# A change to a kernel

A Trainium2 kernel in raw Bass. Each change is traced through the code before it is run; then its result is given, and at the end why.

## The inputs

From the reference program:

~~~python
kernel_name = 'mk_sandwich_d1_jaxref_r4_c14b80'
_drawn_inputs = setup_inputs
def setup_inputs(seed: int=0):
    np.random.seed(seed)
    _w = jnp.asarray
    def _L0_attn_setup():
        import jax, jax.numpy as jnp
        import numpy as np
        D_MODEL = 256
        N_HEADS = 16
        HEAD_DIM = D_MODEL // N_HEADS
        MAX_LEN = 512
        BATCH = 2
        SEQ = 512
        key = jax.random.key(seed)
        ks = jax.random.split(key, 10)
        s = 1.0 / np.sqrt(D_MODEL)
        inp = {'x': jax.random.normal(ks[0], (BATCH, SEQ, D_MODEL), dtype=jnp.float32), 'Wq': jax.random.uniform(ks[1], (D_MODEL, D_MODEL), jnp.float32, -s, s), 'bq': jax.random.uniform(ks[2], (D_MODEL,), jnp.float32, -s, s), 'Wk': jax.random.uniform(ks[3], (D_MODEL, D_MODEL), jnp.float32, -s, s), 'bk': jax.random.uniform(ks[4], (D_MODEL,), jnp.float32, -s, s), 'Wv': jax.random.uniform(ks[5], (D_MODEL, D_MODEL), jnp.float32, -s, s), 'bv': jax.random.uniform(ks[6], (D_MODEL,), jnp.float32, -s, s), 'Wo': jax.random.uniform(ks[7], (D_MODEL, D_MODEL), jnp.float32, -s, s), 'bo': jax.random.uniform(ks[8], (D_MODEL,), jnp.float32, -s, s), 'rel_emb': jax.random.normal(ks[9], (MAX_LEN * 2 - 1, HEAD_DIM), dtype=jnp.float32)}
        return inp
    _L0_attn_in = _L0_attn_setup()
    def _L0_ffn_setup():
        import jax, jax.numpy as jnp
        import numpy as np
        B, S, D = (8, 1024, 256)
        E, R, K = (6, 16, 2)
        key = jax.random.key(seed)
        ks = jax.random.split(key, 9)
        sc = 0.02
        return {'x': jax.random.normal(ks[0], (B, S, D), jnp.float32), 'base_W': jax.random.normal(ks[1], (D, D), jnp.float32) * sc, 'base_b': jax.random.normal(ks[2], (D,), jnp.float32) * sc, 'shared_A': jax.random.normal(ks[3], (R, D), jnp.float32) * sc, 'shared_B': jax.random.normal(ks[4], (D, R), jnp.float32) * sc, 'routed_A': jax.random.normal(ks[5], (E, R, D), jnp.float32) * sc, 'routed_B': jax.random.normal(ks[6], (E, D, R), jnp.float32) * sc, 'router_W': jax.random.normal(ks[7], (E, D), jnp.float32) * sc, 'router_b': jax.random.normal(ks[8], (E,), jnp.float32) * sc}
    _L0_ffn_in = _L0_ffn_setup()
    _d = {'L0_attn_x': _L0_attn_in['x'], 'L0_attn_Wq': _L0_attn_in['Wq'], 'L0_attn_bq': _L0_attn_in['bq'], 'L0_attn_Wk': _L0_attn_in['Wk'], 'L0_attn_bk': _L0_attn_in['bk'], 'L0_attn_Wv': _L0_attn_in['Wv'], 'L0_attn_bv': _L0_attn_in['bv'], 'L0_attn_Wo': _L0_attn_in['Wo'], 'L0_attn_bo': _L0_attn_in['bo'], 'L0_attn_rel_emb': _L0_attn_in['rel_emb'], 'L0_ffn_base_W': _L0_ffn_in['base_W'], 'L0_ffn_base_b': _L0_ffn_in['base_b'], 'L0_ffn_shared_A': _L0_ffn_in['shared_A'], 'L0_ffn_shared_B': _L0_ffn_in['shared_B'], 'L0_ffn_routed_A': _L0_ffn_in['routed_A'], 'L0_ffn_routed_B': _L0_ffn_in['routed_B'], 'L0_ffn_router_W': _L0_ffn_in['router_W'], 'L0_ffn_router_b': _L0_ffn_in['router_b']}
    _x0 = _d['L0_attn_x']
    _d['L0_attn_x'] = jax.random.normal(jax.random.fold_in(jax.random.key(seed), 1), (16, 1024, 256), dtype=_x0.dtype)
    del _x0
    return _d
def setup_inputs(seed=0):
    import zlib
    import numpy as np
    out = dict(_drawn_inputs(seed))
    spreads = {}
    factors = {}
    for name, (base, spread) in spreads.items():
        noise = np.random.default_rng([zlib.crc32(name.encode()), seed]).standard_normal(out[name].shape)
        drawn = base * np.exp(spread * noise) if base else spread * noise
        out[name] = jnp.asarray(drawn.astype(out[name].dtype))
    for name, factor in factors.items():
        out[name] = (out[name] * factor).astype(out[name].dtype)
    return out
~~~

## The kernel

This version passes the check below. Parts that the changes do not touch are left out, as marked.

~~~python
from contextlib import ExitStack
import numpy as np
import concourse.bass as bass
from concourse import mybir
B, L, D = 16, 1024, 256
H, HD = 16, 16
MAX_LEN = 512
NREL = 2 * MAX_LEN - 1
E, R = 6, 16
P = 128
NT = B * L // P
TPB = L // P
JC = L // P
NJP = JC // 2
# ... lines 15 to 24 stand in the diff
EPS = 1e-5
NBUF = 3
def buffer(t, g):
    return (t * NG + g) % NBUF
def sandwich_kernel(nc, x, wqT, bq, wkT, bk, wvT, bv, woT, bo, relT, baseT, base_b,
                    shAT, shBT, roAT, roBT, rtT, rtb, out):
    f32, f16 = mybir.dt.float32, mybir.dt.float16
    ALU = mybir.AluOpType
    ACT = mybir.ActivationFunctionType
    AX = mybir.AxisListType
# ... lines 35 to 41 stand in the diff
            return ctx.enter_context(nc.sbuf_tensor(name, shape, dt))
        def sem(name):
            return ctx.enter_context(nc.semaphore(name))
# ... lines 45 to 53 stand in the diff
        one = sb("one", [P, 1])
        w_q = sb("w_q", [P, 2, D])
        w_k = sb("w_k", [P, 2, D])
        w_v = sb("w_v", [P, 2, D])
# ... lines 58 to 61 left out
        w_q2 = sb("w_q2", [P, 2, 2, D], f16)
        w_k2 = sb("w_k2", [P, 2, 2, D], f16)
        w_v2 = sb("w_v2", [P, 2, 2, D], f16)
        w_o2 = sb("w_o2", [P, 2, 2, D], f16)
        w_base2 = sb("w_base2", [P, 2, 2, D], f16)
        w_a2 = sb("w_a2", [P, 2, 2, NH], f16)
        w_b2 = sb("w_b2", [NA, 2, D], f16)
# ... lines 69 to 71 left out
        b_base = sb("b_base", [P, D])
        b_rt = sb("b_rt", [P, E])
        relf = sb("relf", [HD, NREL])
        tf = sb("tf", [HD, NU + 1])
# ... lines 76 to 88 stand in the diff
        parts = sb("parts", [P, NJP, H, 17])
        nmt = sb("nmt", [P, NJP, H])
        nmin = sb("nmin", [P, H])
        dm = sb("dm", [P, NJP, H])
        wst = sb("wst", [P, NJP, H])
        wp = sb("wp", [P, NJP, H, 17])
        osum = sb("osum", [P, H, 17])
        rden = sb("rden", [P, H])
        o = sb("o", [P, H, HD])
        oT = sb("oT", [P, 2, P])
        oT2 = sb("oT2", [P, 2, 2, P], f16)
# ... lines 100 to 102 left out
        xT2 = sb("xT2", [P, 2, 2, P], f16)
# ... lines 104 to 109 left out
        qkh = sb("qkh", [P, 4, P], f16)
        qkl = sb("qkl", [P, 4, P], f16)
# ... lines 112 to 121 left out
        x1T2 = sb("x1T2", [P, 2, 2, P], f16)
# ... lines 123 to 153 left out
        hT2 = sb("hT2", [NA, 2, P], f16)
        osum2 = sb("osum2", [P, 2, H, 17])
        y20 = sb("y20", [P, D])
        y2 = sb("y2", [P, D])
        y2n = sb("y2n", [P, D])
        res = sb("res", [P, D])
# ... lines 160 to 168 stand in the diff
        s_tsplit = sem("s_tsplit")
        s_tst = sem("s_tst")
        s_tws = sem("s_tws")
        s_tw = [sem(f"s_tw{j}") for j in range(NJP)]
        s_ks = [sem(f"s_ks{j}") for j in range(NJP)]
        s_vs = [sem(f"s_vs{j}") for j in range(NJP)]
        s_raw = sem("s_raw")
        s_mask = sem("s_mask")
        s_scores = sem("s_scores")
        s_rmax = sem("s_rmax")
        s_maxT = sem("s_maxT")
        s_nm = sem("s_nm")
        s_shift = sem("s_shift")
        s_exp = sem("s_exp")
        s_pv = sem("s_pv")
        s_ot = sem("s_ot")
        s_ott = sem("s_ott")
        s_part = sem("s_part")
        s_dm = sem("s_dm")
        s_wst = sem("s_wst")
        s_wp = sem("s_wp")
# ... lines 190 to 195 left out
        s_nmtp = sem("s_nmtp")
        s_nmt = sem("s_nmt")
# ... lines 198 to 211 left out
        s_hw = sem("s_hw")
        s_hTp = sem("s_hTp")
# ... lines 214 to 225 left out
        s_xT = sem("s_xT")
        s_qkp = sem("s_qkp")
        s_qkf = sem("s_qkf")
# ... lines 229 to 231 left out
        s_vf = sem("s_vf")
        s_v = sem("s_v")
        s_vst = sem("s_vst")
        s_nmr = sem("s_nmr")
# ... lines 236 to 246 left out
        def batch_of(t):
            return t // TPB
        assert (NT - 2) % NBUF == 0
        def passes(eng, tile):
            tile(-TPB, 0, att=False, proj=True, a=False, b=False)
            with eng.Fori(1, TPB) as n:
                tile(n - TPB, n, att=False, proj=True, a=False, b=False)
            tile(0, TPB, att=True, proj=True, a=False, b=False, ph=0)
            tile(1, TPB + 1, att=True, proj=True, a=True, b=False, ph=1)
            with nc.Fori(2, NT, NBUF, engines=(eng.engine,), hint_back_edge=True) as t:
                for k in range(NBUF):
                    tile(t + k, t + (k + TPB), att=True, proj=True, a=True, b=True, ph=(2 + k) % NBUF)
            tile(NT, None, att=False, proj=False, a=True, b=True, ph=NT % NBUF)
            tile(NT + 1, None, att=False, proj=False, a=False, b=True)
        @block.sync
        def _(sp):
            def const(dst, src):
                sp.dma_start(dst, src).then_inc(s_const, 16)
            def two(a):
                return a.rearrange("(c p) n -> p c n", p=P)
            sp.sem_inc(s_out, 16)
            const(relf[:, :], relT)
            for dst, src in ((w_q, wqT), (w_k, wkT), (w_v, wvT), (w_o, woT), (w_base, baseT)):
                const(dst[:, :, :], two(src))
# ... lines 271 to 278 left out
            for dst, src in ((b_v, bv), (b_o, bo), (b_base, base_b), (b_rt, rtb)):
                const(dst[:, :], src.rearrange("(a n) -> a n", a=1).to_broadcast((P, src.shape[0])))
            const(xin[:, :], x[0:P, :])
            assert N_CONST == 16 * 20
            sp.wait_ge(s_xn, 1)
            sp.dma_start(xin[:, :], x[P:2 * P, :]).then_inc(s_x, 16)
            sp.wait_ge(s_tsplit, 2)
# ... lines 286 to 315 stand in the diff
                sp.dma_start(vs[:, 2 * jp:2 * jp + 2, :, :].rearrange("p c h d -> p c (h d)"),
                             src.rearrange("c p f -> p c f")).then_inc(s_vs[jp], 16)
            def after(sem, value):
                sp.wait_ge(sem, value)
                sp.sem_inc(s_step, 1)
            def tile(b, it, att, proj, a, bb, new=False, last=False, end=False, wrap=False, first=False):
                t = b * TPB + it
                n = t + TPB
                if att:
                    if not first:
                        after(s_scores, t * NG)
                        load_window(it, NJP - 1)
                        if new:
                            after(s_qkst, n * 64)
                            load_keys(b, NJP - 1)
                    after(s_mask, t * NI + NI)
                    if last:
# ... lines 333 to 335 left out
                if a:
                    after(s_x1, t - 1)
                    row = (t - 1) * P
                    sp.dma_start(xr[:, :], x[row:row + P, :] if isinstance(row, int)
                                 else x[bass.ds(row, P), :]).then_inc(s_xr, 16)
                if new:
                    after(s_pv, t * NJP)
                    after(s_vst, n * 16)
                    load_values(b, NJP - 1)
                if att and not end:
                    nit = 0 if last else it + 1
                    after(s_scores, t * NG + NI)
                    load_window(nit, 0)
                    if last:
                        load_keys(b + 1, 0)
                if proj:
                    after(s_xn, n + 2)
                    row = it * P if wrap else (n + 2) * P
                    sp.dma_start(xin[:, :], x[row:row + P, :] if isinstance(row, int)
                                 else x[bass.ds(row, P), :]).then_inc(s_x, 16)
                if last and not end:
                    after(s_pv, t * NJP + 1)
                    load_values(b + 1, 0)
                if att and not end:
                    after(s_scores, t * NG + 2 * NI)
# ... lines 361 to 363 left out
                if proj:
                    after(s_qks, n + 1)
                    for part, src in ((0, qkh), (1, qkl)):
                        for sel in range(2):
                            dst = qk_s[part, sel, b + 1].rearrange("(c p) t -> p c t", p=P)
                            sp.dma_start(dst[:, :, it * P:it * P + P] if isinstance(it, int)
                                         else dst[:, :, bass.ds(it * P, P)],
                                         src[:, 2 * sel:2 * sel + 2, :]).then_inc(s_qkst, 16)
# ... lines 372 to 379 left out
                if proj:
                    after(s_v, n + 1)
                    dst = v_s[n] if isinstance(n, int) else v_s[bass.ds(n, 1)].rearrange("a p f -> (a p) f")
                    sp.dma_start(dst, vpad[:, :, :].rearrange("p h d -> p (h d)")).then_inc(s_vst, 16)
# ... lines 384 to 386 left out
                if bb:
                    after(s_res, t - 1)
                    row = (t - 2) * P
                    sp.dma_start(out[row:row + P, :] if isinstance(row, int)
                                 else out[bass.ds(row, P), :], res[:, :]).then_inc(s_out, 16)
            tile(-1, 0, False, True, False, False)
            with sp.Fori(1, TPB) as it:
                tile(-1, it, False, True, False, False)
            for jp in range(NJP):
                load_window(0, jp)
            sp.wait_ge(s_qkst, TPB * 64)
            load_raw(0, 0)
            load_keys(0, 0)
            sp.wait_ge(s_vst, TPB * 16)
            load_values(0, 0)
            for jp in range(1, NJP):
# ... lines 403 to 406 left out
            with sp.Fori(2, TPB - 1) as it:
                tile(0, it, True, True, True, True)
            tile(0, TPB - 1, True, True, True, True, last=True)
            def batch(b, wrap=False, turn=False, end=False):
                tile(b, 0, True, True, True, True, new=True, wrap=wrap)
                with sp.Fori(1, TPB - 1 - turn) as it:
# ... lines 413 to 415 left out
                tile(b, TPB - 1, True, True, True, True, last=True, end=end, wrap=wrap or turn)
            with sp.Fori(1, B - 2) as b:
# ... lines 418 to 422 left out
            sp.wait_ge(s_out, NT * 16 + 16)
            sp.wait_ge(s_x, (NT + TPB + 1) * 16)
            sp.wait_ge(s_qkst, (NT + TPB) * 64)
            sp.wait_ge(s_vst, (NT + TPB) * 16)
        @block.gpsimd
        def _(pool):
            g = nc.gpsimd
            g.memset(ident[:, :], 1.0)
# ... lines 431 to 446 stand in the diff
                                channel_multiplier=mult)
# ... lines 448 to 475 stand in the diff
                return g.tensor_tensor(dst[:, :], ve[:, :], mhalf[:, :], ALU.pow)
            def split(two, whole, inc):
                g.tensor_tensor(two[0], whole, ones_like(whole), ALU.mult)
                pool.drain()
                g.tensor_tensor(two[1], whole, two[0], ALU.subtract).then_inc(inc, 1)
            def ones_like(x):
                return one[0:x.shape[0], :].to_broadcast(tuple(x.shape))
            def flat(x):
                return x.rearrange("p c i -> p (c i)")
            def tile(t, n, att, proj, a, b, ph=None):
                if att:
                    if isinstance(t, int) and t == 0:
                        pool.wait_ge(s_raw, 96)
                        for i in range(NI - 1):
                            mask(i)
                    pool.wait_ge(s_scores, t * NG)
                    mask(NI - 1)
# ... lines 493 to 496 left out
                if proj:
                    pool.wait_ge(s_xT, n + 1)
# ... lines 499 to 501 left out
                if a:
                    pool.wait_ge(s_wst, t)
                    pool.wait_ge(s_part, t * NJP)
                    g.tensor_tensor(wp[:, :, :, :].rearrange("p j h d -> p (j h) d"),
                                    parts[:, :, :, :].rearrange("p j h d -> p (j h) d"),
                                    wst[:, :, :].rearrange("p j (h a) -> p (j h) a", a=1)
                                    .to_broadcast((P, NJP * H, 17)), ALU.mult).then_inc(s_wp, 1)
                    pool.drain()
# ... lines 510 to 513 left out
                    pool.drain()
                    g.tensor_tensor(osum[:, :, :].rearrange("p h d -> p (h d)"), o2[:, 0:n2 // 2],
                                    o2[:, n2 // 2:n2], ALU.add).then_inc(s_osum, 1)
                if proj:
                    pool.wait_ge(s_qkf, n + 1)
                    g.tensor_tensor(qkb[:, :, :], qkf[:, :, :],
                                    b_qk[:, :].rearrange("p (e a) -> p e a", a=1).to_broadcast((P, 4, P)), ALU.add)
                    pool.drain()
# ... lines 522 to 526 left out
                if proj:
                    pool.wait_ge(s_vst, n * 16)
                    pool.wait_ge(s_vf, n + 1)
                    g.tensor_tensor(vpad[:, :, 0:HD], vf[:, :].rearrange("p (h d) -> p h d", d=HD),
                                    b_v[:, :].rearrange("p (h d) -> p h d", d=HD), ALU.add).then_inc(s_v, 1)
# ... lines 532 to 550 left out
                if att:
                    pool.wait_ge(s_raw, t * 96 + 192)
                    pool.wait_ge(s_scores, t * NG + NG - NI + 1)
# ... lines 554 to 557 left out
                if att:
                    for i in range(1, NI - 1):
                        pool.wait_ge(s_scores, t * NG + NG - NI + i + 1)
# ... lines 561 to 568 left out
        @block.tensor
        def _(pe):
            mm = nc.tensor.matmul
# ... lines 572 to 603 stand in the diff
                    for c in range(2):
                        for q in range(4):
                            h = 4 * col + q
                            last = mm(pw[32 * q:32 * q + 32, col * P:(col + 1) * P], vs[:, 2 * jp + c, h, :],
                                      prob[:, jp % 2, c, h, :], start=(c == 0), stop=(c == 1))
                return last
            def transpose_parts(stage):
                pe.wait_ge(s_ot, stage + 1)
                for col in range(4):
                    last = nc.tensor.transpose(pw[:, col * P:(col + 1) * P], ot[:, col, :], ident[:, :])
                last.then_inc(s_ott, 1)
            def transpose2(dst, src):
                for c in range(2):
                    last = nc.tensor.transpose(dst[:, c * P:(c + 1) * P], src[:, c * P:(c + 1) * P],
                                               ident[:, :])
                return last
            def product(dst, *pairs):
                steps = [(lhs(i), rhs(j)) for lhs, rhs in pairs for i, j in ((0, 0), (0, 1), (1, 0))]
                for m, (lhs, rhs) in enumerate(steps):
                    last = mm(dst, lhs, rhs, start=(m == 0), stop=(m == len(steps) - 1))
# ... lines 624 to 636 stand in the diff
                if g == 3 and b:
# ... lines 638 to 644 stand in the diff
                if g == 11 and a:
                    pe.wait_ge(s_oT2, t)
                    product(p_t, *both(oT2, w_o2)).then_inc(s_wo, 1)
                    return s_y0, t
                if g == 10 and b:
                    pe.wait_ge(s_hw, t - 1)
                    nc.tensor.transpose(p_n[0:NA, :], hw[:, :], ident[:, :]).then_inc(s_hTp, 1)
                    return s_hT, t - 1
                if g == 12 and b:
                    pe.wait_ge(s_hT2, t - 1)
                    product(p_t, *both(x1T2, w_base2), (lambda i: hT2[:, i, :], lambda j: w_b2[:, j, :]))\
                        .then_inc(s_y2p, 1)
                    return s_y20, t - 1
# ... lines 658 to 679 stand in the diff
                    if jp == 0:
                        pe.wait_ge(s_xn, n + 1)
                        transpose2(pw[:, 0:2 * P], xn).then_inc(s_xTp, 1)
                    elif jp == 1:
                        pe.wait_ge(s_xT2, n + 1)
                        for m, w in enumerate((w_q2, w_k2)):
                            for e in range(2):
                                last = product(pw[:, (2 * m + e) * P:(2 * m + e + 1) * P],
                                               *both(w, xT2, slice(e * P, (e + 1) * P)))
                        last.then_inc(s_qkp, 1)
# ... lines 690 to 726 stand in the diff
            A = nc.scalar.activation
            act.wait_ge(s_const, N_CONST)
            act.wait_ge(s_cdve, 1)
            def copy(dst, src):
                return A(dst, src, ACT.Copy)
            def exp(g, buf, count, free):
                jp, i = divmod(g, NI)
                act.wait_ge(s_shift, count)
                if not (isinstance(free, int) and free <= 0):
                    act.wait_ge(s_pv, free)
                A(prob[:, jp % 2, :, :, i * IW:(i + 1) * IW],
# ... lines 738 to 757 stand in the diff
                        act.wait_ge(s_hp, t - 1)
                        copy(hf[:, :], p_t[:, 0:NH]).then_inc(s_hf, 1)
                    if g == 10 and b:
                        act.wait_ge(s_hTp, t - 1)
                        copy(hT[:, :], p_n[0:NA, :]).then_inc(s_hT, 1)
                    if g == 11 and a:
                        act.wait_ge(s_wo, t)
                        copy(y0[:, :], p_t).then_inc(s_y0, 1)
# ... lines 766 to 801 stand in the diff
        def _(dve):
            v = nc.vector
            def stats(st, mv, src):
                v.bn_stats(st[:, :], src)
                dve.drain()
                return v.bn_aggr(mv[:, :], st[:, :])
            def normal(dst, src, mv, rs):
                return v.tensor_scalar(dst, src, mv[:, 0:1], rs[:, 0:1], ALU.subtract, ALU.mult)
            dve.wait_ge(s_const, N_CONST)
            stats(st0, mv0, xin[:, :]).then_inc(s_mv0, 1)
            v.tensor_scalar(w_k[:, :, :], w_k[:, :, :], HD ** -0.5, None, ALU.mult)
            v.tensor_scalar(b_qk[:, 2:4], b_qk[:, 2:4], HD ** -0.5, None, ALU.mult)
            dve.drain()
# ... lines 815 to 818 left out
            dve.drain()
# ... lines 820 to 827 left out
            v.tensor_copy(tf[:, 1 + MAX_LEN + NREL:NU + 1],
                          relf[:, NREL - 1:NREL].to_broadcast((HD, NU - MAX_LEN - NREL)))
            dve.drain()
            v.tensor_copy(th[:, :], tf[:, :]).then_inc(s_tsplit, 1)
# ... lines 832 to 837 stand in the diff
                                axis=AX.X, op=ALU.max, apply_transpose=True).then_inc(s_rmax, 1)
# ... lines 839 to 852 stand in the diff
                    dve.drain()
                    v.tensor_tensor(dm[:, :, :], nmin[:, :].rearrange("p (a h) -> p a h", a=1)
                                    .to_broadcast((P, NJP, H)), nmt[:, :, :], ALU.subtract).then_inc(s_dm, 1)
                if g == 2 and proj:
                    dve.wait_ge(s_x, (n + 1) * 16)
                    stats(st0, mv0, xin[:, :]).then_inc(s_mv0, 1)
                if g == 3 and proj:
# ... lines 860 to 862 left out
                if g == 4 and b:
                    dve.wait_ge(s_hf, t - 1)
                    v.tensor_tensor(lg[:, :], hf[:, NA:NH], b_rt[:, :], ALU.add)
                    dve.drain()
                    v.tensor_reduce(nlm[:, :], lg[:, :], axis=AX.X, op=ALU.max, negate=True).then_inc(s_lg, 1)
                if g == 5 and b:
                    dve.wait_ge(s_eg, t - 1)
                    v.reciprocal(rg[:, :], gsum[:, :])
                    dve.drain()
                    v.tensor_scalar(gate[:, :], eg[:, :], rg[:, 0:1], None, ALU.mult)
                    ge = gate[:, :].rearrange("p (e a) -> p e a", a=1).to_broadcast((P, E, E))
                    gf = gate[:, :].rearrange("p (a f) -> p a f", a=1).to_broadcast((P, E, E))
                    dve.drain()
                    v.tensor_tensor(ceq[:, :, :], gf, ge, ALU.is_equal)
                    v.tensor_tensor(cgt[:, :, :], gf, ge, ALU.is_gt)
                if g == 6 and b:
                    dve.drain()
                    v.tensor_tensor(ceqt[:, :, :], ceq[:, :, :], tri[:, :, :], ALU.mult)
                    dve.drain()
# ... lines 882 to 888 stand in the diff
                    v.tensor_tensor(o[:, :, :], osum[:, :, 0:HD], rden[:, :].rearrange("p (h a) -> p h a", a=1)
                                    .to_broadcast((P, H, HD)), ALU.mult).then_inc(s_o, 1)
                if g == 7 and b:
                    dve.drain()
                    v.scalar_tensor_tensor(out=sw[:, :], in0=rank[:, :], scalar=2.0, in1=gate[:, :],
                                           op0=ALU.is_lt, op1=ALU.mult)
                    v.tensor_copy(hw[:, 0:R], hf[:, 0:R])
                if g == 8 and b:
                    dve.drain()
                    v.tensor_reduce(ssum[:, :], sw[:, :], axis=AX.X, op=ALU.add)
                    dve.drain()
                    v.tensor_scalar(ssume[:, :], ssum[:, :], 1e-6, None, ALU.add)
                if g == 9 and b:
                    dve.drain()
                    v.reciprocal(rss[:, :], ssume[:, :])
                    dve.drain()
                    v.tensor_scalar(swn[:, :], sw[:, :], rss[:, 0:1], None, ALU.mult)
                    dve.drain()
                    v.tensor_tensor(hw[:, R:NA].rearrange("p (e r) -> p e r", r=R),
                                    hf[:, R:NA].rearrange("p (e r) -> p e r", r=R),
                                    swn[:, :].rearrange("p (e a) -> p e a", a=1).to_broadcast((P, E, R)),
                                    ALU.mult).then_inc(s_hw, 1)
# ... lines 911 to 924 left out
                    normal(y2n[:, :], y2[:, :], mv3, rs3).then_inc(s_y2n, 1)
                if g == 15 and a:
                    dve.wait_ge(s_rs2, t)
# ... lines 928 to 937 stand in the diff
    import concourse.bacc as bacc
    from concourse.bass_utils import run_bass_kernel_spmd
    def a(name):
        return np.asarray(inputs[name])
    laid = {
        "x": a("L0_attn_x").reshape(B * L, D),
# ... lines 944 to 956 left out
    for name, array in laid.items():
        arrays[name] = np.ascontiguousarray(array)
        aps[name] = nc.dram_tensor(name, arrays[name].shape, mybir.dt.from_np(arrays[name].dtype),
                                   kind="ExternalInput").ap()
    out = nc.dram_tensor("out", (B * L, D), mybir.dt.float32, kind="ExternalOutput").ap()
    sandwich_kernel(nc, out=out, **aps)
    r = run_bass_kernel_spmd(nc, [arrays], core_ids=[0])
    return r.results[0]["out"].reshape(B, L, D)
~~~

## The check

Each version is built for the chip and then run in the instruction-level simulator with its race detector on. The run must end, and the outputs must be finite and agree with the reference within bounds. A version can fail by a data race, a semaphore race, a deadlock, NaN or inf, wrong values, a read of memory that it has not written, or a refusal by the build. The simulator fills memory that was never written with NaN and refuses most reads of bytes that still belong to an earlier tile.

## Change 1, to the kernel above

~~~diff
--- before.py
+++ after.py
@@ -15,10 +15,12 @@
 IW = 32
 NI = P // IW
 NG = NJP * NI
-ROWS = 96
+HALF = 64
+ROWS = HALF + 3 * HD
+LAG = 2
 SPLIT = (0, 0, 1)
 SPLIT_ST = (0, 1, 0)
-TWC = 3 * P
+TWC = 2 * P
 NU = 2 * L
 NA = R + E * R
 NH = NA + E
@@ -35,7 +37,7 @@
     qk_s = nc.dram_tensor("qk_s", (2, 2, B + 1, D, L), f16, kind="Internal").ap()
     v_s = nc.dram_tensor("v_s", ((B + 1) * TPB, P, H * 32), f32, kind="Internal").ap()
     t_s = nc.dram_tensor("t_s", (2, HD, NU + 1), f16, kind="Internal").ap()
-    tw_s = nc.dram_tensor("tw_s", (ROWS, NU), f16, kind="Internal").ap()
+    tw_s = nc.dram_tensor("tw_s", (3 * HD, NU), f16, kind="Internal").ap()
     ctx = ExitStack()
     with ctx:
         def sb(name, shape, dt=f32):
@@ -45,9 +47,7 @@
         ident = sb("ident", [P, P])
         ident16 = sb("ident16", [P, P], f16)
         pick = sb("pick", [P, H // 2, P], f16)
-        mask_h = sb("mask_h", [H, 2, IW], f16)
-        mask_q = sb("mask_q", [ROWS, H, IW], f16)
-        mask_r = sb("mask_r", [ROWS, H, IW], f16)
+        mask_h = sb("mask_h", [P, 2, IW], f16)
         tri = sb("tri", [P, E, E])
         mhalf = sb("mhalf", [P, 1])
         eps = sb("eps", [P, 1])
@@ -76,13 +76,13 @@
         th = sb("th", [HD, NU + 1], f16)
         tl = sb("tl", [HD, NU + 1], f16)
         tw = sb("tw", [ROWS, NJP, TWC], f16)
-        ks = sb("ks", [ROWS, H // 2, L], f16)
+        ks = sb("ks", [ROWS, H, NJP, P], f16)
         vs = sb("vs", [P, JC, H, 32])
         raw = sb("raw", [ROWS, H, P], f16)
-        qm = sb("qm", [ROWS, NI, H, IW], f16)
-        rm = sb("rm", [ROWS, NI, IW // 2, H, 2], f16)
+        qc = sb("qc", [ROWS, NI, H, IW], f16)
+        qr = sb("qr", [ROWS, NI, IW, H], f16)
         prob = sb("prob", [P, 2, 2, H, P])
-        r1 = sb("r1", [P, H + P], f16)
+        r1 = sb("r1", [P, 3 * H], f16)
         nm = sb("nm", [P, 2, P], f16)
         nmm = sb("nmm", [P, 2, IW], f16)
         ot = sb("ot", [P, 4, P])
@@ -160,9 +160,10 @@
         sc = ctx.enter_context(nc.psum_tensor("sc", [P, 6, 512], f32))
         pw = ctx.enter_context(nc.psum_tensor("pw", [P, 512], f32))
         pm = ctx.enter_context(nc.psum_tensor("pm", [P, 512], f32))
-        p_max = pm[:, 0:2 * P]
+        p_max = pm[0:3 * 32, 0:2 * P]
         p_n = pm[:, 2 * P:3 * P]
         p_t = pm[:, 2 * P:4 * P]
+        p_nm = pm[:, 4 * P - H:4 * P]
         s_const = sem("s_const")
         s_cpool = sem("s_cpool")
         s_cdve = sem("s_cdve")
@@ -286,30 +287,30 @@
             sp.dma_start(t_s[0], th[:, :]).then_inc(s_tst, 16)
             sp.dma_start(t_s[1], tl[:, :]).then_inc(s_tst, 16)
             sp.wait_ge(s_tst, 32)
-            for s in range(2):
-                for k, part in enumerate(SPLIT_ST):
-                    r = (3 * s + k) * HD
-                    sp.dma_start(tw_s[r:r + HD, :], t_s[part, :, 1 - s:1 - s + NU]).then_inc(s_tws, 16)
-            sp.wait_ge(s_tws, 6 * 16)
+            for k, part in enumerate(SPLIT_ST):
+                sp.dma_start(tw_s[k * HD:(k + 1) * HD, :], t_s[part, :, 1:1 + NU]).then_inc(s_tws, 16)
+            sp.wait_ge(s_tws, 3 * 16)
             def load_window(it, jp):
                 u = (TPB - 1) * P - it * P + 2 * P * jp
-                sp.dma_start(tw[:, jp, :], tw_s[:, bass.ds(u, TWC)] if not isinstance(u, int)
-                             else tw_s[:, u:u + TWC]).then_inc(s_tw[jp], 16)
+                for c in range(2):
+                    v = u + c * P
+                    sp.dma_start(tw[c * HALF:c * HALF + 3 * HD, jp, :],
+                                 tw_s[:, bass.ds(v, TWC)] if not isinstance(v, int)
+                                 else tw_s[:, v:v + TWC]).then_inc(s_tw[jp], 16)
             def load_raw(b, it):
-                for s in range(2):
+                for c in range(2):
                     for k, part in enumerate(SPLIT):
-                        r = (3 * s + k) * HD
+                        r = c * HALF + k * HD
                         src = qk_s[part, 0, b].rearrange("(h d) t -> d h t", d=HD)
                         sp.dma_start(raw[r:r + HD, :, :], src[:, :, it * P:it * P + P] if isinstance(it, int)
                                      else src[:, :, bass.ds(it * P, P)]).then_inc(s_raw, 16)
             def load_keys(b, jp):
-                for s in range(2):
+                for c in range(2):
                     for k, part in enumerate(SPLIT_ST):
-                        r = (3 * s + k) * HD
-                        src = qk_s[part, 1, b].rearrange("(h s d) t -> s d h t", s=2, d=HD)
-                        j = 2 * P * jp
-                        sp.dma_start(ks[r:r + HD, :, j:j + 2 * P], src[s, :, :, j:j + 2 * P])\
-                          .then_inc(s_ks[jp], 16)
+                        r = c * HALF + k * HD
+                        src = qk_s[part, 1, b].rearrange("(h d) t -> d h t", d=HD)
+                        j = (2 * jp + c) * P
+                        sp.dma_start(ks[r:r + HD, :, jp, :], src[:, :, j:j + P]).then_inc(s_ks[jp], 16)
             def load_values(b, jp):
                 n = b * TPB + 2 * jp
                 src = v_s[n:n + 2] if isinstance(n, int) else v_s[bass.ds(n, 2)]
@@ -431,16 +432,15 @@
             g.memset(ident16[:, :], 1.0)
             g.memset(pick[:, :, :], 0.0)
             g.memset(mask_h[:, :, :], 1.0)
-            g.memset(mask_q[:, :, :], 1.0)
-            g.memset(mask_r[:, :, :], 1.0)
+            g.memset(raw[:, :, :], 0.0)
+            g.memset(r1[:, :], 0.0)
+            g.memset(nm[:, :, :], 0.0)
+            g.memset(nmm[:, :, :], 0.0)
             g.memset(tri[:, :, :], 1.0)
             g.memset(mhalf[:, :], -0.5)
             g.memset(eps[:, :], EPS)
             g.memset(one[:, :], 1.0)
             g.memset(vpad[:, :, :], 1.0)
-            g.memset(nmm[:, :, :], 0.0)
-            g.memset(nm[:, :, :], 0.0)
-            g.memset(r1[:, :], 0.0)
             pool.drain()
             def keep(v, op, base, pattern, mult):
                 g.affine_select(out=v, in_=v, compare_op=op, fill=0.0, base=base, pattern=pattern,
@@ -448,28 +448,24 @@
             keep(ident[:, :], ALU.is_equal, 0, [[-1, P]], 1)
             keep(ident16[:, :], ALU.is_equal, 0, [[-1, P]], 1)
             half_h = H // 2
-            for h0 in (0, half_h):
+            for h0 in (0, half_h, HALF, HALF + half_h):
                 g.affine_select(out=pick[:, :, :], in_=pick[:, :, :], compare_op=ALU.not_equal, fill=1.0,
                                 base=-h0, pattern=[[-1, half_h], [0, P]], channel_multiplier=1)
                 pool.drain()
-            keep(mask_h[:, 0, :], ALU.is_ge, half_h - 1, [[0, IW]], -1)
-            keep(mask_h[:, 1, :], ALU.is_ge, -half_h, [[0, IW]], 1)
-            half = ROWS // 2
-            q4 = mask_q[:, :, :].rearrange("p (h s) i -> p h s i", s=2)
-            r4 = mask_r[:, :, :].rearrange("p h (i s) -> p h i s", s=2)
-            keep(q4[:, :, 0, :], ALU.is_ge, half - 1, [[0, H // 2], [0, IW]], -1)
-            keep(q4[:, :, 1, :], ALU.is_ge, -half, [[0, H // 2], [0, IW]], 1)
-            keep(r4[:, :, :, 0], ALU.is_ge, half - 1, [[0, H], [0, IW // 2]], -1)
-            keep(r4[:, :, :, 1], ALU.is_ge, -half, [[0, H], [0, IW // 2]], 1)
+            for r in (0, HALF):
+                m = mask_h[r:r + HALF, :, :]
+                keep(m[:, 0, :], ALU.is_ge, half_h - 1, [[0, IW]], -1)
+                keep(m[:, 1, :], ALU.is_ge, H - 1, [[0, IW]], -1)
+                pool.drain()
+                keep(m[:, 1, :], ALU.is_ge, -half_h, [[0, IW]], 1)
+                pool.drain()
             keep(tri[:, :, :], ALU.is_gt, 0, [[1, E], [-1, E]], 0)
             pool.drain().then_inc(s_cpool, 1)
             def mask(i):
                 src = raw[:, :, i * IW:(i + 1) * IW]
-                g.tensor_tensor(qm[:, i, :, :], src, mask_q[:, :, :], ALU.mult)
-                g.tensor_tensor(rm[:, i, :, :, :].rearrange("p i h s -> p h i s"),
-                                src.rearrange("p h (i s) -> p h i s", s=2),
-                                mask_r[:, :, :].rearrange("p h (i s) -> p h i s", s=2),
-                                ALU.mult).then_inc(s_mask, 1)
+                g.tensor_tensor(qc[:, i, :, :], src, one[0:ROWS, :].rearrange("p (a b) -> p a b", a=1)
+                                .to_broadcast((ROWS, H, IW)), ALU.mult)
+                g.tensor_copy(qr[:, i, :, :].rearrange("p i h -> p h i"), src).then_inc(s_mask, 1)
             def rstd(dst, mv, ve):
                 g.tensor_tensor(ve[:, :], mv[:, 1:2], eps[:, :], ALU.add)
                 pool.drain()
@@ -572,32 +568,38 @@
             pe.wait_ge(s_const, N_CONST)
             pe.wait_ge(s_cpool, 1)
             pe.wait_ge(s_cdve, 1)
-            def scores(g, c, buf):
+            def content(g, buf):
                 jp, i = divmod(g, NI)
-                bank = sc[:, 2 * buf + c, :]
-                out3 = bank.rearrange("p (h i) -> p h i", i=IW)
-                j = (2 * jp + c) * P
-                for h in range(H // 2):
-                    last = mm(bank[:, 2 * h * IW:(2 * h + 2) * IW], ks[:, h, j:j + P],
-                              qm[:, i, 2 * h:2 * h + 2, :].rearrange("p h i -> p (h i)"),
-                              start=(h == 0), stop=False, skip_group_check=True)
-                for k in range(IW // 2):
-                    u = P - 1 - (i * IW + 2 * k) + c * P
-                    last = mm(out3[:, :, 2 * k:2 * k + 2], tw[:, jp, u:u + P], rm[:, i, k, :, :],
-                              start=False, stop=False, skip_group_check=True)
+                for h in range(H):
+                    for c in range(2):
+                        r = slice(c * HALF, c * HALF + 3 * HD)
+                        mm(sc[:, 2 * buf + c, h * IW:(h + 1) * IW], ks[r, h, jp, :], qc[r, i, h, :],
+                           start=(h == 0), stop=False, skip_group_check=True)
+            def rel(g, buf):
+                jp, i = divmod(g, NI)
+                for k in range(IW):
+                    u = P - 1 - (i * IW + k)
+                    for c in range(2):
+                        r = slice(c * HALF, c * HALF + 3 * HD)
+                        last = mm(sc[:, 2 * buf + c, :].rearrange("p (h i) -> p h i", i=IW)[:, :, k],
+                                  tw[r, jp, u:u + P], qr[r, i, k, :],
+                                  start=False, stop=False, skip_group_check=True)
                 return last
             def transpose_max(g_count):
                 pe.wait_ge(s_rmax, g_count)
                 for c in range(2):
-                    last = mm(p_max[:, c * P:(c + 1) * P], r1[:, c * H:c * H + P], ident16[:, :], start=True, stop=True)
+                    for r in (0, HALF):
+                        last = mm(p_max[r:r + 32, c * P:(c + 1) * P], r1[:, c * H:c * H + 32], ident16[:, :],
+                                  start=True, stop=True)
                 last.then_inc(s_maxT, 1)
             def shift(buf, g_count):
                 pe.wait_ge(s_nm, g_count)
-                for c in range(2):
-                    pairs = sc[:, 2 * buf + c, :].rearrange("p (s h i) -> p s h i", s=2, i=IW)
-                    for h in range(H // 2):
-                        last = mm(pairs[:, :, h, :], pick[:, h, :], nmm[:, :, :],
-                                  start=False, stop=True, skip_group_check=True)
+                for h in range(H // 2):
+                    for c in range(2):
+                        r = slice(c * HALF, (c + 1) * HALF)
+                        pairs = sc[:, 2 * buf + c, :].rearrange("p (s h i) -> p s h i", s=2, i=IW)
+                        last = mm(pairs[:, :, h, :], pick[r, h, :], nmm[r, :, :],
+                                  start=False, stop=(h == H // 2 - 1), skip_group_check=True)
                 last.then_inc(s_shift, 1)
             def pv(jp, half):
                 for col in (2 * half, 2 * half + 1):
@@ -624,13 +626,8 @@
                 return last
             def both(lhs, rhs, cols=slice(None)):
                 return [(lambda i, c=c: lhs[:, i, c, cols], lambda j, c=c: rhs[:, j, c, :]) for c in range(2)]
-            def mixed(t, g, att, a, b):
-                jp, k = divmod(g, NI)
-                if k == 1 and (a if jp == 0 else att):
-                    mm(p_n[:, 0:H], nm[:, (jp - 1) % 2, :], ident16[:, 0:H], start=True, stop=True)\
-                        .then_inc(s_nmtp, 1)
-                    return s_nmt, t * NJP + jp
-                if g == 0 and b:
+            def mixed(t, g, a, b):
+                if g == 1 and b:
                     pe.wait_ge(s_xn1, t - 1)
                     transpose2(p_t, xn1).then_inc(s_x1Tp, 1)
                     return s_x1T, t - 1
@@ -638,7 +635,7 @@
                     pe.wait_ge(s_x1T2, t - 1)
                     product(p_t[:, 0:NH], *both(x1T2, w_a2)).then_inc(s_hp, 1)
                     return s_hf, t - 1
-                if g == 8 and a:
+                if g == 9 and a:
                     pe.wait_ge(s_o, t)
                     transpose2(p_t, o[:, :, :].rearrange("p h d -> p (h d)")).then_inc(s_oTp, 1)
                     return s_oT, t
@@ -658,22 +655,10 @@
                 return None
             def wide(t, n, g, att, proj, a):
                 jp, k = divmod(g, NI)
-                if k and (a if jp == 0 else att):
-                    pj = (jp - 1) % NJP
-                    if k == 1:
-                        pe.wait_ge(s_exp, t * NG + g - 1)
-                        pe.wait_ge(s_vs[pj], batch_of(t - 1 if jp == 0 else t) * 16 + 16)
-                        if proj and jp < 3:
-                            pe.wait_ge((s_xT, s_qkf, s_vf)[jp], n + 1)
-                        else:
-                            pe.wait_ge(s_part, t * NJP + jp - 1)
-                        pv(pj, 0)
-                    elif k == 2:
-                        pv(pj, 1).then_inc(s_pv, 1)
-                    else:
-                        transpose_parts(t * NJP + jp - 1)
-                if k == 0 and jp < 3 and proj:
-                    if a if jp == 0 else att:
+                if k == 0 and (a if jp < 2 else att):
+                    transpose_parts(t * NJP + jp - 2)
+                if k == 1 and jp < 3 and proj:
+                    if a if jp < 2 else att:
                         pe.wait_ge(s_part, t * NJP + jp - 1)
                     elif jp == 0:
                         pe.wait_ge(s_vf, n)
@@ -690,37 +675,53 @@
                     else:
                         pe.wait_ge(s_qkf, n + 1)
                         product(pw[:, 0:D], *both(xT2, w_v2)).then_inc(s_vp, 1)
+                if k >= 2 and (a if jp == 0 else att):
+                    pj = (jp - 1) % NJP
+                    if k == 2:
+                        pe.wait_ge(s_exp, t * NG + NI * jp)
+                        pe.wait_ge(s_vs[pj], batch_of(t - 1 if jp == 0 else t) * 16 + 16)
+                        if proj and jp < 3:
+                            pe.wait_ge((s_xT, s_qkf, s_vf)[jp], n + 1)
+                        else:
+                            pe.wait_ge(s_part, t * NJP + jp - 1)
+                        pv(pj, 0)
+                    else:
+                        pv(pj, 1).then_inc(s_pv, 1)
             def tile(t, n, att, proj, a, b, ph=None):
                 read = None
                 for g in range(NG):
                     jp, k = divmod(g, NI)
-                    old = a if g == 0 else att
+                    old = a if g < LAG else att
+                    count = t * NG + g - LAG + 1
+                    if read is not None:
+                        pe.wait_ge(*read)
+                    if k == 3 and (a if jp == 0 else att):
+                        pe.wait_ge(s_nmt, t * NJP + jp)
+                    if old:
+                        transpose_max(count)
+                    wide(t, n, g, att, proj, a)
+                    if old:
+                        pe.wait_ge(s_nmr, count)
+                    read = mixed(t, g, a, b)
+                    if k == 2 and (a if jp == 0 else att):
+                        for q in range(4):
+                            last = mm(p_nm[32 * q:32 * q + 32, :], nm[:, (jp - 1) % 2, 32 * q:32 * q + 32],
+                                      ident16[:, 0:H], start=True, stop=True)
+                        last.then_inc(s_nmtp, 1)
                     if att:
                         if k == 0:
-                            pe.wait_ge(s_tw[jp], t * 16 + 16)
+                            pe.wait_ge(s_tw[jp], t * 32 + 32)
                             pe.wait_ge(s_ks[jp], batch_of(t) * 96 + 96)
                         if jp == 0:
                             pe.wait_ge(s_mask, t * NI + k + 1)
                         free = t * NG + g - NBUF + 1
                         if not (isinstance(free, int) and free <= 0):
                             pe.wait_ge(s_exp, free)
-                        scores(g, 0, buffer(ph, g))
-                    if read is not None:
-                        pe.wait_ge(*read)
+                        content(g, buffer(ph, g))
                     if old:
-                        transpose_max(t * NG + g)
+                        shift(buffer(ph, g - LAG), count)
                     if att:
-                        scores(g, 1, buffer(ph, g)).then_inc(s_scores, 1)
-                    wide_first = k == 1 or g in (0, 8)
-                    if wide_first:
-                        wide(t, n, g, att, proj, a)
-                    if old:
-                        pe.wait_ge(s_nmr, t * NG + g)
-                    read = mixed(t, g, att, a, b)
-                    if not wide_first:
-                        wide(t, n, g, att, proj, a)
-                    if old:
-                        shift(buffer(ph, g - 1), t * NG + g)
+                        rel(g, buffer(ph, g)).then_inc(s_scores, 1)
             passes(pe, tile)
         @block.scalar
         def _(act):
@@ -738,20 +739,27 @@
                   sc[:, 2 * buf:2 * buf + 2, :].rearrange("p c (h i) -> p c h i", i=IW),
                   ACT.Exp).then_inc(s_exp, 1)
             def before(g, t, ph):
-                pg = (g - 1) % NG
-                exp(pg, buffer(ph, g - 1), t * NG + g, (t - 1 if g == 0 else t) * NJP + pg // NI - 1)
+                pg = (g - LAG) % NG
+                exp(pg, buffer(ph, g - LAG), t * NG + g - LAG + 1,
+                    (t - 1 if g < LAG else t) * NJP + pg // NI - 1)
             def tile(t, n, att, proj, a, b, ph=None):
                 for g in range(NG):
                     jp, k = divmod(g, NI)
                     stage = t * NJP + jp - 1
                     pj = (jp - 1) % NJP
                     old = a if jp == 0 else att
-                    if k == 1 and old:
+                    if k == 2 and old:
                         act.wait_ge(s_nmtp, stage + 1)
                         if jp == 1 and a:
                             act.wait_ge(s_dm, t)
-                        copy(nmt[:, pj, :], p_n[:, 0:H]).then_inc(s_nmt, 1)
-                    if g == 0 and b:
+                        copy(nmt[:, pj, :], p_nm).then_inc(s_nmt, 1)
+                    if k == 0 and (a if jp < 2 else att):
+                        act.wait_ge(s_ott, stage)
+                        if jp == 2 and a:
+                            act.wait_ge(s_wp, t)
+                        copy(parts[:, (jp - 2) % NJP, :, :],
+                             pw[:, :].rearrange("p (h d) -> p h d", d=32)[:, :, 0:17]).then_inc(s_part, 1)
+                    if g == 1 and b:
                         act.wait_ge(s_x1Tp, t - 1)
                         copy(x1T[:, :, :].rearrange("p c i -> p (c i)"), p_t).then_inc(s_x1T, 1)
                     if g == 3 and b:
@@ -766,36 +774,30 @@
                     if g == 12 and b:
                         act.wait_ge(s_y2p, t - 1)
                         copy(y20[:, :], p_t).then_inc(s_y20, 1)
-                    if g == 2 and a:
+                    if g == 4 and a:
                         act.wait_ge(s_dm, t)
                         A(wst[:, :, :], dm[:, :, :], ACT.Exp).then_inc(s_wst, 1)
                     if g == 5 and b:
                         act.wait_ge(s_lg, t - 1)
                         A(eg[:, :], lg[:, :], ACT.Exp, bias=nlm[:, 0:1], accum_out=gsum[:, :]).then_inc(s_eg, 1)
-                    if k == 2 and old:
+                    if k == 3 and old:
                         act.wait_ge(s_pv, stage + 1)
                         copy(ot[:, :, :].rearrange("p c i -> p (c i)"), pw[:, :]).then_inc(s_ot, 1)
-                    if k == 3 and old:
-                        act.wait_ge(s_ott, stage + 1)
-                        if jp == 1 and a:
-                            act.wait_ge(s_wp, t)
-                        copy(parts[:, pj, :, :],
-                             pw[:, :].rearrange("p (h d) -> p h d", d=32)[:, :, 0:17]).then_inc(s_part, 1)
-                    if g == 0 and proj:
+                    if g == 1 and proj:
                         act.wait_ge(s_xTp, n + 1)
                         copy(xT[:, :, :].rearrange("p c i -> p (c i)"), pw[:, 0:2 * P]).then_inc(s_xT, 1)
-                    if g == 4 and proj:
+                    if g == 5 and proj:
                         act.wait_ge(s_qkp, n + 1)
                         act.wait_ge(s_qks, n)
                         copy(qkf[:, :, :].rearrange("p e i -> p (e i)"), pw[:, :]).then_inc(s_qkf, 1)
-                    if g == 8 and proj:
+                    if g == 9 and proj:
                         act.wait_ge(s_vp, n + 1)
                         act.wait_ge(s_v, n)
                         copy(vf[:, :], pw[:, 0:D]).then_inc(s_vf, 1)
-                    if g == 8 and a:
+                    if g == 9 and a:
                         act.wait_ge(s_oTp, t)
                         copy(oT[:, :, :].rearrange("p c i -> p (c i)"), p_t).then_inc(s_oT, 1)
-                    if a if g == 0 else att:
+                    if a if g < LAG else att:
                         before(g, t, ph)
             passes(act, tile)
         @block.vector
@@ -832,6 +834,7 @@
             dve.drain()
             v.tensor_tensor(tl[:, :], tf[:, :], th[:, :], ALU.subtract).then_inc(s_tsplit, 1)
             dve.wait_ge(s_cpool, 1)
+            v.memset(p_max, 0.0)
             def maxima(buf, count):
                 dve.wait_ge(s_scores, count)
                 v.tensor_reduce(r1[:, 0:2 * H], sc[:, 2 * buf:2 * buf + 2, :].rearrange("p c (h i) -> p (c h) i", i=IW),
@@ -839,14 +842,14 @@
             def spread(g, count):
                 jp, i = divmod(g, NI)
                 dve.wait_ge(s_maxT, count)
-                part = nm[0:H, jp % 2, i * IW:(i + 1) * IW]
-                v.tensor_reduce(part, p_max[0:H, :].rearrange("h (q i) -> h i q", i=IW), axis=AX.X, op=ALU.max,
+                part = nm[0:3 * 32, jp % 2, i * IW:(i + 1) * IW]
+                v.tensor_reduce(part, p_max.rearrange("h (q i) -> h i q", i=IW), axis=AX.X, op=ALU.max,
                                 negate=True).then_inc(s_nmr, 1)
                 dve.drain()
-                v.tensor_tensor(nmm[0:H, :, :], part.rearrange("h (a i) -> h a i", a=1)
-                                .to_broadcast((H, 2, IW)), mask_h[:, :, :], ALU.mult).then_inc(s_nm, 1)
+                v.tensor_tensor(nmm[0:3 * 32, :, :], part.rearrange("h (a i) -> h a i", a=1)
+                                .to_broadcast((3 * 32, 2, IW)), mask_h[0:3 * 32, :, :], ALU.mult).then_inc(s_nm, 1)
             def side(g, t, n, proj, a, b):
-                if g == 1 and a:
+                if g == 3 and a:
                     dve.wait_ge(s_nmt, t * NJP)
                     v.tensor_reduce(nmin[:, :], nmt[:, :, :].rearrange("p j h -> p h j"), axis=AX.X,
                                     op=ALU.min)
@@ -882,7 +885,7 @@
                     v.tensor_tensor(cadd[:, :, :], cgt[:, :, :], ceqt[:, :, :], ALU.add)
                     dve.drain()
                     v.tensor_reduce(rank[:, :], cadd[:, :, :], axis=AX.X, op=ALU.add)
-                if g == 7 and a:
+                if g == 8 and a:
                     dve.wait_ge(s_osum, t)
                     v.reciprocal(rden[:, :], osum[:, :, 16])
                     dve.drain()
@@ -928,10 +931,10 @@
                     normal(xn1[:, :], x1[:, :], mv2, rs2).then_inc(s_xn1, 1)
             def tile(t, n, att, proj, a, b, ph=None):
                 for g in range(NG):
-                    if a if g == 0 else att:
-                        spread((g - 1) % NG, t * NG + g)
-                    if att:
-                        maxima(buffer(ph, g), t * NG + g + 1)
+                    if a if g < LAG else att:
+                        spread((g - LAG) % NG, t * NG + g - LAG + 1)
+                    if a if g < LAG - 1 else att:
+                        maxima(buffer(ph, g - LAG + 1), t * NG + g - LAG + 2)
                     side(g, t, n, proj, a, b)
             passes(dve, tile)
 def kernel(**inputs):
~~~

### Trace

1. Hunks in order.
- Constants: HALF=64, ROWS=112, LAG=2, TWC=256.
- `tw_s` shrinks to 48 rows.
- `mask_h` grows to 128 partitions; `mask_q` and `mask_r` go.
- `ks` becomes [112,16,4,128]; `qm`/`rm` become `qc`/`qr`; `r1` becomes [128,48].
- `p_max` = pm[0:96, 0:256]; new `p_nm` = pm[:, 496:512], inside `p_t` = pm[:, 256:512].
- SP loads: 3 `tw_s` DMAs, 2 DMAs per window, raw and keys at rows 0..47 and 64..111.
- Pool: memset of `raw`, new `pick` and `mask_h` fills, `mask` becomes two copies.
- PE: `content`, `rel`, row-tiled `shift`, column-tiled `transpose_max`.
- PE: `mixed` steps move to g 1 and 9; `wide` and `tile` are reordered; the `p_nm` matmuls come at k==2.
- ACT: exp lags by 2; copies move.
- DVE: `v.memset(p_max, 0.0)`, 96-partition `spread`, moved `side` steps, lagged `maxima`.

2. SP counts. `load_window` gives 2×16 per call against `s_tw[jp] >= t*32+32`. `load_keys` gives 6×16=96 against `batch_of(t)*96+96`. `load_raw` still gives 96. `s_tws` gets 3×16. The largest window is it=0, jp=3: u=896+768=1664, v=1792, end 2048=NU, in bounds. `ks` grows from 16 KiB to 16×4×128×2 = 16 KiB, the same size.

3. Do the unchanged SP and Pool waits on `s_scores` still protect `tw`, `ks`, `qc`, `qr`? `rel(...).then_inc(s_scores, 1)` sits on the last matmul of step g. The Trainium skill, TensorE page, states matmuls complete in program order, so count t*16+g+1 covers `content(g)` and `rel(g)`. The meaning of the count is unchanged, and those waits hold.

4. Is the `raw` memset ordered with the first `load_raw`? SP waits `s_qkst >= TPB*64` first. Those stores follow `s_qks` and PE products, and PE waits on `s_cpool`, raised after `pool.drain()`. Rows 48..63 of `raw` are zero before `mask` copies them.

5. Row tiles in `content`, `rel`, `shift`: c=0 uses rows 0.., c=1 rows 64.., with outputs `sc[:, 2*buf+c]`, separate banks. The `start=(h == 0)` matmul clears each bank once; later heads overwrite cleared columns and `rel` accumulates. `transpose_max` and the `p_nm` matmuls differ only in column tile, which the Trainium skill, PSUM page, allows within one bank.

6. Shift values. `r1[:, c*16:c*16+32]` reaches column 47; columns 32..47 are memset to 0. `p_max` row h holds head h for both c; rows 16..31 are finite filler, zeroed by `mask_h` (`is_ge, half_h-1` and `is_ge, H-1`). `pick` has ones at partition h, h+8, 64+h, 72+h, matching `pick[r, h, :]`. `nmm` rows 96..127 stay zero. `ident16[:, 0:H]` selects `nm` rows 0..15. The arithmetic agrees with the old form.

7. The new `v.memset(p_max, 0.0)` follows `dve.wait_ge(s_cpool, 1)` and carries no increment. It writes bank pm, partitions 0..95. `spread` reads rows 32..63, which only this memset writes. The first DVE read comes tiles later, with the drain of `stats` at g==2 between. The first PE write to pm is `transpose_max(1)` at tile 0, g=2, behind `s_rmax >= 1`, raised by a later DVE instruction after those drains. In the eight projection-only tiles a, b and att are false and PE touches only `pw`. The order holds.

8. Bank pm, PE against DVE and ACT. `transpose_max(count)` follows `shift(count-1)`, which waited `s_nm`, so the last `spread` read is done. `pe.wait_ge(s_nmr, count)` precedes `mixed` and the `p_nm` matmuls. `pe.wait_ge(*read)` at the next step precedes `transpose_max`. At k==3 `pe.wait_ge(s_nmt, t*NJP+jp)` covers the `p_nm` copy: tile 0, jp=1 gives 1, the first copy; tile 1, jp=0 gives 4, after three copies in tile 0 and one at g=2.

9. Does a `mixed` write share a step with the `p_nm` write? k==2 means g = 2, 6, 10, 14. `mixed` writes at g = 1, 3, 9, 10, 11, 12. At g=10 both occur once b is true, first at t=2:
- PE: `nc.tensor.transpose(p_n[0:NA, :], hw, ident).then_inc(s_hTp, 1)`, bank pm, columns 256..383, partitions 0..111.
- PE, with no wait between: four `mm(p_nm[32*q:32*q+32, :], ...)`, bank pm, columns 496..511, all four quadrants, then `s_nmtp`.
- ACT at g=10: first `act.wait_ge(s_nmtp, stage + 1)` with `copy(nmt[:, pj, :], p_nm)`, later `act.wait_ge(s_hTp, t - 1)` with `copy(hT, p_n[0:NA, :])`.
Can ACT read `p_n` while PE still writes `p_nm`? ACT passes `s_nmtp >= stage+1` before it reaches the `hT` copy. For t=2, jp=2: stage+1 = 8+1+1 = 10. PE increments: 3 in tile 0, 4 in tile 1, g=2, 6, 10 in tile 2, total 10. The wait is met only by the last `p_nm` matmul of g=10, so both ACT reads follow all PE writes of that step. At g=11 PE waits `s_hT` (read) and `s_nmt` before `transpose_max` and the `w_o2` product, which overwrites columns 496..511.

10. ACT against DVE on pm. ACT copies follow PE writes that followed `s_nmr`; the next `spread` waits `s_maxT`, which follows the read waits. In the tail tile NT (att false), `old` holds for g=0,1 only; `p_nm` at g=2 follows `s_nmr` of g=1 and `s_x1T`. `p_t` data from g=1 and g=9 is read before g=2 and g=10 by `pe.wait_ge(*read)`.

11. Bank `pw` per stage: k=0 `transpose_parts` waits `s_ot >= t*4+jp-1`, the copy after the last `pv`. k=1 projection waits `s_part >= t*4+jp-1` (t=1, jp=0: two copies in tile 0 plus g=0, 3). At t=0, jp=1 the projection skips that wait, but `pv` has not run; is `xT`'s read of `pw` ordered? `s_xT2` follows `s_xT`. k=2 `pv` waits the projection's copy or `s_part`. `pv` waits `s_exp >= t*16+4jp`; ACT issues that exp at g=4jp+1, needing only the shift of that step.

12. Score buffers. `content(g)` waits `s_exp >= t*16+g-2`, the exp of step g-3, issued by ACT at g-1 after `shift` at PE step g-1. DVE at g runs `spread(count g-1)`, then `maxima(count g)`. Does `maxima(count g)` overwrite `r1` while `transpose_max(g-1)` reads it? `spread` waited `s_maxT >= g-1` just before. At tile 0, g=1 there is no earlier read. `shift` on a buffer follows its `maxima` through `s_rmax`, `s_maxT`, `s_nm`.

13. `nm` halves: group jp-1 is finished at step 4jp+1, read by PE at 4jp+2, rewritten at 4jp+6, after `s_maxT`.

14. Side chain. `nmin` at DVE g=3 waits `s_nmt >= 4t` (ACT g=2); `wst` at ACT g=4; `parts[3]` is copied at ACT g=4, ahead of it; Pool waits `s_part >= 4t`, reached there; ACT g=8 waits `s_wp`. Pool's later position after `s_xT` (ACT g=1) and before `s_qkf` (ACT g=5) is consistent. `s_osum` feeds DVE g=8, PE g=9. SP's `after(s_pv, t*NJP)` (PE g=3) precedes the stores; `s_vs[3]` is needed at the next tile's g=2. Pool lines 493-496, 499-501, 532-550 and DVE lines 911-924 are left out.

15. Weighing. No printed wait forms a cycle and every count matches. The riskiest new access is the pair of ACT reads of bank pm at g=10 beside the `p_nm` matmuls, closed by `act.wait_ge(s_nmtp, stage + 1)`; next is the unsignalled `p_max` memset, closed by `s_rmax`. The forecast is a pass, with a remaining risk from the omitted lines and from the 48-row operands at build.

Verdict before the run: it passes the check (chance of passing: 62 in 100).

### Result

The version passed the check. It also gave the right result on a Trainium2 chip.

## Why change 1 passed

A near version failed with a data race:

~~~text
PsumBankConflict: PSUM bank conflict (core 0): Activation READ(pm) and the earlier PE WRITE(pm) both use PSUM bank 7, partitions 0-31, and nothing orders them: the earlier instruction is PE instruction #5587 and engine Activation is only synchronized with PE instructions through #5586.
Prior Instruction I-7901 :  PE Matmult wait:S[s_hw]>=R[PE_tmp_6614] out=[dt.float32@pm_set+256:[[512, 112], [1, 128]]] in=[dt.float32@ident_set:[[128, 128], [1, 128]], dt.float32@hw_set:[[112, 128], [1, 112]]] start_tensor_calc=True stop_tensor_calc=True is_transpose=True tile_size=(128, 128) tile_position=(0, 0)  update:S[s_hTp]++1
[cut]
~~~

From that version to this one:

~~~diff
--- before.py
+++ after.py
@@ -703,4 +703,5 @@
                     if old:
                         pe.wait_ge(s_nmr, count)
+                    read = mixed(t, g, a, b)
                     if k == 2 and (a if jp == 0 else att):
                         for q in range(4):
@@ -708,5 +709,4 @@
                                       ident16[:, 0:H], start=True, stop=True)
                         last.then_inc(s_nmtp, 1)
-                    read = mixed(t, g, a, b)
                     if att:
                         if k == 0:
~~~

The tightest place is step g=10 with b true, where PE writes PSUM tensor `pm` twice for ACT: the transpose of `hw` into `p_n[0:NA, :]` in `mixed`, which raises `s_hTp`, and the four `p_nm` matmuls, whose last raises `s_nmtp`. ACT at that step first runs `act.wait_ge(s_nmtp, stage + 1)` and `copy(nmt[:, pj, :], p_nm)`, and only later waits on `s_hTp`. The code's order decides the case: `read = mixed(t, g, a, b)` stands before the `p_nm` matmuls, so `s_nmtp` is raised by the last PE write to `pm` in that step. Matmuls complete in program order, as step 3 noted, so that one wait covers the transpose too.

The near version placed `mixed` after `last.then_inc(s_nmtp, 1)`. ACT was then synchronized only through #5586, while #5587 (I-7901, the transpose waiting on `s_hw` and updating `s_hTp`) came next. The message is cut before naming the ACT read, but the code fixes it: the `hT` copy waits on `s_hTp`, which the transpose itself raises, and the only ACT read of `pm` whose wait ends at the matmul just before the transpose is the `p_nm` copy. Its columns 496..511 do not overlap the transpose's 256..383, but the Trainium skill, PSUM page, states that two engines on one bank and quadrant collide even at disjoint columns, which agrees with the message's bank 7, partitions 0-31. A chip run of the near version is not shown.

The trace in hindsight. Step 9 decided it: it found both PE writes to `pm` at g=10, noted the transpose precedes the `p_nm` matmuls, and closed both ACT reads with `s_nmtp` at 10 for t=2, which recounts as 3+4+3. Step 11 is false in "ACT issues that exp at g=4jp+1, needing only the shift": `exp` also runs `act.wait_ge(s_pv, free)`, there with free = 4t+jp-2, raised by an earlier `pv`, so no cycle follows. Step 14 rested on left-out Pool and DVE lines, as did step 4's link through `s_qks` and step 11's `s_xT2` order. The result settles those lines and the build of the 48-row operands.

To carry over. When a reorder puts two PE writes into one PSUM bank and quadrant in the same step, with no wait on the first ACT or DVE reader between them, check that the semaphore that reader waits on is raised by the last of those writes. Disjoint columns in the same bank and quadrant give no protection.
